# A change to a kernel

A Trainium2 kernel in raw Bass. Each change is traced through the code before it is run; then its result is given, and at the end why.

## The inputs

From the reference program:

~~~python
kernel_name = 'mk_adj_ffn_d2_adj_r2_4f2064'
~~~

The reference program's inputs, by name, type and shape:

~~~text
x: float32 [2048, 512]
adj: float32 [2048, 2048]
L0_gnn_W_seq: float32 [512, 512]
L0_gnn_a1: float32 [32]
L0_gnn_a2: float32 [32]
L0_gnn_W_out: float32 [512, 512]
L0_gnn_b_out: float32 [512]
L0_ffn_gate_w: float32 [512, 8]
L0_ffn_w_gate: float32 [8, 512, 384]
L0_ffn_w_up: float32 [8, 512, 384]
L0_ffn_w_down: float32 [8, 384, 512]
L1_ffn_Wr: float32 [512, 8]
L1_ffn_br: float32 [8]
L1_ffn_W1: float32 [8, 512, 2048]
L1_ffn_b1: float32 [8, 2048]
L1_ffn_W2: float32 [8, 2048, 512]
L1_ffn_b2: float32 [8, 512]
~~~

## The kernel

This version passes the check below. Parts that the changes do not touch are left out, as marked.

~~~python
from contextlib import ExitStack
import concourse.bass as bass
from concourse import mybir
F32 = mybir.dt.float32
F32R = mybir.dt.float32r
BF16 = mybir.dt.bfloat16
FP8 = mybir.dt.float8e4
U32 = mybir.dt.uint32
I32 = mybir.dt.int32
ALU = mybir.AluOpType
ACT = mybir.ActivationFunctionType
AX = mybir.AxisListType
RMAX = bass.bass_isa.ReduceOp.max
P = 128
N = 2048
D = 512
NT = N // P
KD = D // P
H = 16
DH = D // H
C1 = DH + 1
E = 8
TOPK = 2
I0 = 384
KI = I0 // P
BR = 256
NB0 = N * TOPK // BR + E - 1
HID = 2048
CAP = N * TOPK // E
CT = CAP // P
WC = D + 2 * H
EPS = 1e-5
SLOPE = 0.2
BIG = 1e30
TIE = 64.0
FAR = 1.0e6
SENT = 16 * NT * TOPK
START = 3
def rounds(eng, total, period, step, tail=2, head=0):
# ... lines 40 to 50 left out
GROUPS = [slice(0, 2), slice(2, 4)] + FOURS[1:]
GROUP_OF = [g for g, tiles in enumerate(GROUPS) for _ in range(tiles.start, tiles.stop)]
def members(tiles):
    return range(tiles.start, tiles.stop)
class Chain:
    def __init__(self, eng, sem, passed=None):
        self.eng, self.sem, self.n, self.off, self.passed = eng, sem, 0, 0, passed
    def link(self, ins):
        self.n += 1
        ins.then_inc(self.sem, 1)
        self.hold()
    def hold(self):
        self.eng.wait_ge(self.sem, self.off + self.n)
        if self.passed is not None:
            self.eng.sem_inc(self.passed, 1)
    def loop(self, i, per_round):
        self.off = i * per_round
# ... lines 68 to 72 left out
class Ctx:
    def __init__(self, nc, stack, tag):
        self.nc, self.stack, self.tag = nc, stack, tag
    def sb(self, name, shape, dt=F32):
        return self.stack.enter_context(self.nc.sbuf_tensor(f"{self.tag}_{name}", shape, dt))
    def ps(self, name, shape, dt=F32):
        return self.stack.enter_context(self.nc.psum_tensor(f"{self.tag}_{name}", shape, dt))
    def sem(self, name):
        s = self.nc.alloc_semaphore(f"{self.tag}_{name}")
        SPENT.append(s)
        return s
# ... lines 84 to 110 left out
def newton_rsqrt(ch, out, root, value, t):
    ch.link(ch.eng.reciprocal(out, root))
    ch.link(ch.eng.tensor_tensor(t, out, out, ALU.mult))
    ch.link(ch.eng.tensor_tensor(t, t, value, ALU.mult))
    ch.link(ch.eng.tensor_scalar(t, t, -0.5, 1.5, ALU.mult, ALU.add))
    ch.link(ch.eng.tensor_tensor(out, out, t, ALU.mult))
def norm_stats(nc, tag, bn, mean, rstd):
    with ExitStack() as st:
        c = Ctx(nc, st, tag)
        mv = c.sb("mv", [P, NT, 2])
        var = c.sb("var", [P, NT])
        root = c.sb("root", [P, NT])
        t = c.sb("t", [P, NT])
        ch_s, var_ready, root_ready = c.sem("chain"), c.sem("var_ready"), c.sem("root_ready")
        with nc.Block() as block:
            @block.vector
            def _(dve):
                ch = Chain(dve, ch_s)
                for n in range(NT):
                    dve.bn_aggr(mv[:, n, :], bn[:, n, :]).then_inc(ch_s, 1)
                ch.n = NT
                dve.wait_ge(ch_s, NT)
                ch.link(dve.tensor_copy(mean[:], mv[:, :, 0]))
                dve.tensor_scalar(var[:], mv[:, :, 1], EPS, None, ALU.add).then_inc(var_ready, 1)
                dve.wait_ge(root_ready, 1)
                newton_rsqrt(ch, rstd[:], root[:], var[:], t[:])
            @block.scalar
            def _(act):
                act.wait_ge(var_ready, 1)
                act.activation(root[:], var[:], ACT.Sqrt).then_inc(root_ready, 1)
# ... lines 141 to 145 left out
        mm = pe.matmul(out, al, bh, start=False, stop=(j == n - 1))
# ... lines 147 to 149 left out
    def put(item, then=()):
# ... lines 151 to 170 left out
        a_spare, prod, s1T, xn = spare[:, 0:N], spare[:, N:2 * N], spare[0:H, 2 * N:3 * N], spare[:, 3 * N:3 * N + 2 * D]
# ... lines 172 to 180 left out
        var, root, tmp = (c.sb(n, [P, NT]) for n in ("var", "root", "tmp"))
        mv = c.sb("mv", [P, NT, 2])
        diag = prod[:, 0:2 * P].bitcast(BF16).rearrange("p (t n) -> p t n", n=P)
        dif, pos = (prod[:, n * NT * H:(n + 1) * NT * H].rearrange("p (t h) -> p t h", h=H) for n in (1, 2))
# ... lines 185 to 187 left out
        xT = [c.ps(f"xT{u}", [P, KD, P]) for u in range(2)]
# ... lines 189 to 192 left out
        loaded = [c.sem(f"loaded{r}") for r in range(3)]
        cast, turned, evacuated = (c.sem(n) for n in ("cast", "turned", "evacuated"))
        varied, rooted, normed, x_turned, high, low = (
            c.sem(n) for n in ("varied", "rooted", "normed", "x_turned", "high", "low"))
        summed, copied, scored, misc_set, maxed, posed = (
            c.sem(n) for n in ("summed", "copied", "scored", "misc_set", "maxed", "posed"))
# ... lines 199 to 202 left out
        done.cast, done.turned, done.evacuated, done.summed, done.copied, done.scored = cast, turned, evacuated, summed, copied, scored
# ... lines 204 to 291 left out
            def high_part(p):
                act.wait_ge(x_turned, p + 1)
                if p >= 2:
                    act.wait_ge(summed, 2 * p - 2)
                act.copy(hi[p % 2][:], xT[p % 2][:]).then_inc(high, 1)
# ... lines 297 to 361 left out
            def low_part(p):
                dve.wait_ge(high, p + 1)
                dve.tensor_tensor(lo[p % 2][:], xT[p % 2][:], hi[p % 2][:], ALU.subtract).then_inc(low, 1)
# ... lines 365 to 436 left out
            def turn(p):
                pe.wait_ge(normed, p + 1)
                if p >= 2:
                    pe.wait_ge(low, p - 1)
                for j in range(KD):
                    mm = pe.transpose(xT[p % 2][:, j, :], xn[:, (p % 2) * D + j * P:(p % 2) * D + (j + 1) * P], k.ident[:])
                mm.then_inc(x_turned, 1)
# ... lines 444 to 488 left out
    high = upper(vals)
# ... lines 490 to 498 left out
def attention(nc, k, adj8, mask, s1_row, vals, seq, ea, eb, g, ns2, big_s2, s1_rows, tables, tags, total, rows_in, spilled, done,
              x, x_next, x_in, W_out, w_next, w_in):
    HB = NT // 2
    HW = N // 2
# ... lines 503 to 506 left out
        return sum(len(at) for at in COMPARED[:h]) + sum(j <= last for j in COMPARED[h])
# ... lines 508 to 524 left out
        high = upper(vals)
        sums = c.sb("sums", [P, HB, 2 * C1])
        num = c.sb("num", [P, HB, C1])
        acc = [c.ps(f"acc{u}", [P, HB, 256]) for u in range(2)]
# ... lines 529 to 693 left out
        def _(sp):
            for sync, _, _, _, _ in stages:
                sync(sp)
        @block.gpsimd
        def _(pool):
            for _, gpsimd, _, _, _ in stages:
                gpsimd(pool)
        @block.scalar
        def _(act):
            for _, _, scalar, _, _ in stages:
                scalar(act)
        @block.vector
        def _(dve):
            for _, _, _, vector, _ in stages:
                vector(dve)
        @block.tensor
        def _(pe):
            for _, _, _, _, tensor in stages:
                tensor(pe)
# ... lines 713 to 716 left out
    k.ident = c.sb("ident", [P, P])
    k.identb = c.sb("identb", [P, P], BF16)
    k.before = c.sb("before", [P, P], BF16)
    k.ones = c.sb("ones", [P, P], BF16)
    k.zerob = c.sb("zerob", [P, P], BF16)
    k.zeros = c.sb("zeros", [P, D])
    k.expert_id = c.sb("expert_id", [P, E])
# ... lines 724 to 732 left out
        bias = c.sb("bias", [P, D])
# ... lines 734 to 740 left out
        xT = [c.ps(f"xT{u}", [P, KD, P]) for u in range(2)]
        out = [c.ps(f"out{u}", [P, D]) for u in range(2)]
        loaded, w_split, w_high = c.sem("loaded"), c.sem("w_split"), c.sem("w_high")
# ... lines 744 to 747 left out
        turned, high, low, summed = c.sem("turned"), c.sem("high"), c.sem("low"), c.sem("summed")
        staged, biased, negated, exped, added = c.sem("staged"), c.sem("biased"), c.sem("negated"), c.sem("exped"), c.sem("added")
        with nc.Block() as block:
            @block.sync
            def _(sp):
                sp.dma_start(bias[:], b_out.rearrange("(a d) -> a d", a=1).to_broadcast([P, D])).then_inc(loaded, 16)
# ... lines 754 to 774 left out
                def high_part(t, u):
                    act.wait_ge(turned, START + t + 1)
                    act.wait_ge(summed, START + t - 1)
                    act.copy(hi[u][:], xT[u][:]).then_inc(high, 1)
# ... lines 779 to 800 left out
                def low_part(t, u):
                    dve.wait_ge(high, t + 1)
                    dve.tensor_tensor(lo[u][:], xT[u][:], hi[u][:], ALU.subtract).then_inc(low, 1)
# ... lines 804 to 842 left out
                def turn(t, u):
                    pe.wait_ge(staged, t + 1)
                    for j in range(KD):
                        mm = pe.transpose(xT[u][:, j, :], tile[:, u, j * P:(j + 1) * P], k.ident[:])
                    mm.then_inc(turned, 1)
# ... lines 848 to 859 left out
def route(nc, k, tag, x_sb, mean, rstd, W_r, b_r, xn, put_at, get_from, weight, block_expert, table=None, spill=None, tag_of=None):
    capped = block_expert is None
    NG = len(GROUPS)
    G = max(g.stop - g.start for g in GROUPS)
# ... lines 864 to 866 left out
        bias = c.sb("bias", [P, E])
        xT = [c.sb(f"xT{u}", [P, KD, G, P]) for u in range(2)]
        lgT = c.sb("lgT", [E, NT, P])
        logits = c.sb("logits", [P, NT, E])
        best = c.sb("best", [P, NT, 8])
        best_id = c.sb("best_id", [P, NT, 8], U32)
        chosen = c.sb("chosen", [P, NT, TOPK])
        hot = [c.sb(f"hot{q}", [P, NT, E]) for q in range(TOPK)]
        sel = c.sb("sel", [P, NT, E], BF16)
        gap = c.sb("gap", [P, NT])
        tail = c.sb("tail", [P, NT])
        before_tile = c.sb("before_tile", [P, NT + 1, E])
        pos = c.sb("pos", [P, NT, E])
        keep = c.sb("keep", [P, NT, E])
# ... lines 881 to 886 left out
        slot = c.sb("slot", [P, TOPK, NT])
        kept = c.sb("kept", [P, TOPK, NT])
        far = c.sb("far", [P, TOPK, NT])
        xT_ps = [c.ps(f"xT_ps{u}", [P, KD, P]) for u in range(2)]
        lgT_ps = [c.ps(f"lgT_ps{u}", [E, G, P]) for u in range(2)]
        lg_ps = c.ps("lg_ps", [P, NT, E])
        rank_ps = c.ps("rank_ps", [P, NT, E])
        total_ps = c.ps("total_ps", [P, NT, E])
        loaded, stored, normed, turned, copied, scored, score_kept, backed = (
            c.sem(x) for x in ("loaded", "stored", "normed", "turned", "copied", "scored", "score_kept", "backed"))
        chosen_s, ranked, placed, put, gapped, exped, ch_s = (
            c.sem(x) for x in ("chosen", "ranked", "placed", "put", "gapped", "exped", "chain"))
# ... lines 899 to 902 left out
            def _(sp):
                sp.dma_start(w[:], W_r.rearrange("(k p) e -> p k e", p=P)).then_inc(loaded, 16)
                if b_r is not None:
                    sp.dma_start(bias[:], b_r.rearrange("(a d) -> a d", a=1).to_broadcast([P, E])).then_inc(loaded, 16)
                if spill is not None:
                    for q in range(4):
                        sp.dma_start(spill[512 * q:512 * q + 512, :].rearrange("(t p) d -> p t d", p=P),
                                     x_sb[:, 4 * q:4 * q + 4, :]).then_inc(stored, 16)
                    sp.wait_ge(stored, 64)
            if capped:
                @block.gpsimd
                def _(pool):
                    for q in range(TOPK):
                        pool.iota(tag_of[:, q, :, 0], pattern=[[P, NT]], base=0, channel_multiplier=1,
                                  allow_small_or_imprecise_dtypes=True).then_inc(token_set, 1)
                    for g in range(NG):
                        pool.wait_ge(placed, g + 1)
                        dispatch(pool, xn, put_at, table, put, members(GROUPS[g]))
                    pool.wait_ge(token_set, TOPK)
                    pool.wait_ge(tagged, 1)
                    pool.wait_ge(put, SENT)
            @block.scalar
            def _(act):
                def keep_scores(g):
                    act.wait_ge(scored, g + 1)
                    act.copy(lgT[:, GROUPS[g], :], lgT_ps[g % 2][:, 0:len(members(GROUPS[g])), :]).then_inc(score_kept, 1)
# ... lines 929 to 941 left out
                def turn(g):
                    for n in members(GROUPS[g]):
                        pe.wait_ge(normed, n + 1)
                        if n >= 2:
                            pe.wait_ge(copied, n - 1)
                        for j in range(KD):
                            mm = pe.transpose(xT_ps[n % 2][:, j, :], xn[:, n, j * P:(j + 1) * P], k.ident[:])
                        mm.then_inc(turned, 1)
                def score(g):
                    pe.wait_ge(copied, GROUPS[g].stop)
                    if g >= 2:
                        pe.wait_ge(score_kept, g - 1)
                    for j in range(KD):
                        mm = pe.matmul(lgT_ps[g % 2][:, 0:len(members(GROUPS[g])), :], w[:, j, :], xT[g % 2][:, j, 0:len(members(GROUPS[g])), :], start=(j == 0), stop=(j == KD - 1))
                    mm.then_inc(scored, 1)
                def rank(g):
                    pe.wait_ge(chosen_s, g + 1)
                    tiles = GROUPS[g]
                    pe.matmul(rank_ps[:, tiles, :], k.before[:], sel[:, tiles, :], start=True, stop=True)
                    pe.matmul(total_ps[:, tiles, :], k.ones[:], sel[:, tiles, :], start=True, stop=True).then_inc(ranked, 1)
                def turn_back(g):
                    pe.wait_ge(score_kept, g + 1)
                    for n in members(GROUPS[g]):
                        mm = pe.transpose(lg_ps[:, n, :], lgT[:, n, :], k.ident[0:E, 0:E])
                    mm.then_inc(backed, 1)
# ... lines 967 to 982 left out
                def spread(row, n):
                    return row.rearrange("p (a e) -> p a e", a=1).to_broadcast([P, n, E])
# ... lines 985 to 1006 left out
                def rank(g):
                    tiles = GROUPS[g]
                    dve.wait_ge(ranked, g + 1)
                    for n in members(GROUPS[g]):
                        ch.link(dve.tensor_tensor(before_tile[:, n + 1, :], before_tile[:, n, :], total_ps[:, n, :], ALU.add))
                    ch.link(dve.tensor_tensor(pos[:, tiles, :], rank_ps[:, tiles, :], before_tile[:, tiles, :], ALU.add))
                def pick(out, values, tiles):
                    for q in range(TOPK):
                        dve.tensor_tensor(t[q][:, tiles, :], hot[q][:, tiles, :], values[:, tiles, :], ALU.mult).then_inc(ch_s, 1)
                    ch.n += TOPK
                    ch.hold()
                    for q in range(TOPK):
                        dve.tensor_reduce(out[:, q, tiles], t[q][:, tiles, :], AX.X, ALU.add).then_inc(ch_s, 1)
                    ch.n += TOPK
                    ch.hold()
# ... lines 1022 to 1062 left out
def dispatch(pool, xn, put_at, table, put, tiles):
    for n in tiles:
        for q in range(TOPK):
            pool.indirect_dma_start(out=table, out_offset=bass.IndirectOffsetOnAxis(ap=put_at[:, q, n:n + 1], axis=0),
                                    in_=xn[:, n, :], in_offset=None, bounds_check=table.shape[0] - 1,
                                    oob_is_err=False).then_inc(put, 16)
def gather_rows(pool, table, get_from, y, got, added, tiles):
    R = len(got)
# ... lines 1071 to 1076 left out
def add_rows(dve, tile, y, got, added, weight, x_sb):
    R = len(got)
# ... lines 1079 to 1085 left out
def experts_gated(nc, k, block_expert, xn, put_at, table, w_gate, w_up, w_down, returned):
    SB = BR // P
# ... lines 1088 to 1099 left out
        xT_ps = c.ps("xT_ps", [P, KD, BR])
        up_ps = [c.ps(f"up_ps{m}", [P, 2, BR]) for m in range(KI)]
        y_ps = [c.ps(f"y_ps{s}", [P, D]) for s in range(SB)]
        put = c.sem("put")
        w_in = [c.sem(f"w_in{r}") for r in range(2)]
        x_in = [c.sem(f"x_in{r}") for r in range(2)]
        stored = [c.sem(f"stored{s}") for s in range(SB)]
        w_high, w_low, turned, x_high, x_split, up, gated, hidden, h_high, h_split, down, evac = (
            c.sem(n) for n in ("w_high", "w_low", "turned", "x_high", "x_split", "up", "gated", "hidden",
                               "h_high", "h_split", "down", "evac"))
# ... lines 1110 to 1153 left out
            def _(pool):
                dispatch(pool, xn, put_at, table, put, range(NT))
                pool.wait_ge(put, SENT)
# ... lines 1157 to 1259 left out
def graph_product(nc, tag, adjT_dram, adj, src, gather, degree, z_hi, z_lo, out, bn):
    HB = NT // 2
    HW = N // 2
    R = 4
    RY = 8
    with ExitStack() as st:
        c = Ctx(nc, st, tag)
        a = c.sb("a", [P, R, HW])
        at = c.sb("at", [P, R, HW], FP8)
        s = [c.sb(f"s{r}", [P, HW], F32R) for r in range(R)]
        acc = [c.ps(f"acc{b}", [P, D]) for b in range(HB)]
        loaded = [c.sem(f"loaded{r}") for r in range(R)]
        built, used, summed, read, stats = (c.sem(n) for n in ("built", "used", "summed", "read", "stats"))
        made, high, low, kept = (c.sem(n) for n in ("made", "high", "low", "kept"))
        if gather is not None:
            table, get_from, weight = gather
# ... lines 1276 to 1278 left out
            half_dinv, z_scale, mean, var, root, rstd, t = (
# ... lines 1280 to 1282 left out
            mv = c.sb("mv", [P, NT, 2])
            got = [c.sem(f"got{r}") for r in range(RY)]
            added, varied, rooted, ch_s = (c.sem(n) for n in ("added", "varied", "rooted", "chain"))
        def z_tile(j):
            return z[:, j % R, :] if gather is not None else src[:, j, :]
        with nc.Block() as block:
            @block.sync
            def _(sp):
                for half in range(2):
                    for j in range(NT):
                        if half or j >= R:
                            sp.wait_ge(built, half * NT + j - R + 1)
                        cols = slice(half * HW, (half + 1) * HW)
                        sp.dma_start(at[:, j % R, :], adjT_dram[j * P:(j + 1) * P, cols]).then_inc(loaded[j % R], 16)
                        if gather is not None:
                            sp.dma_start(a[:, j % R, :], adj[j * P:(j + 1) * P, cols]).then_inc(loaded[j % R], 16)
# ... lines 1299 to 1308 left out
                def _(pool):
                    for g in range(len(FOURS) + 1):
                        if g < len(FOURS):
                            gather_rows(pool, table, get_from, y, got, added, members(FOURS[g]))
                        for j in members(FOURS[g - 1]) if g else ():
                            build(pool, 0, j)
                    for j in range(NT):
                        build(pool, 1, j)
            @block.vector
            def _(dve):
# ... lines 1319 to 1324 left out
                def finish(half):
# ... lines 1326 to 1343 left out
                else:
# ... lines 1345 to 1353 left out
                    dve.tensor_scalar(half_dinv[:], dinv[:], 0.5, None, ALU.mult).then_inc(dinv_ready, 1)
                    dve.wait_ge(dinv_ready, 1)
                    for g, tiles in enumerate(FOURS):
                        for n in members(FOURS[g]):
                            add_rows(dve, n, y, got, added, weight, src)
                            dve.wait_ge(added, TOPK * n + TOPK)
                            ch.link(dve.bn_stats(bn[:, n, :], src[:, n, :]))
                        for n in members(FOURS[g]):
                            dve.bn_aggr(mv[:, n, :], bn[:, n, :]).then_inc(ch_s, 1)
                        ch.n += len(members(FOURS[g]))
                        ch.hold()
                        dve.tensor_scalar(var[:, tiles], mv[:, tiles, 1], EPS, None, ALU.add).then_inc(varied, 1)
                        ch.link(dve.tensor_copy(mean[:, tiles], mv[:, tiles, 0]))
                        dve.wait_ge(rooted, g + 1)
# ... lines 1368 to 1373 left out
                    dve.wait_ge(kept, NT)
# ... lines 1375 to 1377 left out
            def _(act):
                if gather is not None:
                    act.wait_ge(deg_ready, 1)
                    act.activation(root[:], deg[:], ACT.Sqrt).then_inc(deg_rooted, 1)
                    act.wait_ge(dinv_ready, 1)
                for j in range(NT):
                    if gather is not None:
                        if j % 4 == 0:
                            tiles = FOURS[j // 4]
                            act.wait_ge(varied, j // 4 + 1)
                            act.activation(root[:, tiles], var[:, tiles], ACT.Sqrt).then_inc(rooted, 1)
                        act.wait_ge(made, j + 1)
                    act.copy(z_hi[:, j, :], z_tile(j)).then_inc(high, 1)
                    if gather is not None:
                        act.activation(out[:, j, :], z_tile(j), ACT.Copy, scale=dinv[:, j:j + 1]).then_inc(kept, 1)
# ... lines 1393 to 1398 left out
            def _(pe):
                pe.sem_inc(used, R)
                pe.sem_inc(read, HB)
                with pe.Fori(0, 2) as half:
                    for j in range(NT):
                        pe.wait_ge(built, half * NT + j + 1)
                        pe.wait_ge(low, j + 1)
                        for b in range(HB):
                            if j == 0:
                                pe.wait_ge(read, half * HB + b + 1)
                            lhs = s[j % R][:, b * P:(b + 1) * P]
                            pe.matmul(acc[b][:], lhs, z_hi[:, j, :], start=(j == 0), stop=False)
                            mm = pe.matmul(acc[b][:], lhs, z_lo[:, j, :], start=False, stop=(j == NT - 1))
                            if j == NT - 1:
                                mm.then_inc(summed, 1)
                        if j < NT - 1:
# ... lines 1415 to 1420 stand in the diff
    R = 4
    with ExitStack() as st:
        c = Ctx(nc, st, "moe1")
        raw = c.sb("raw", [P, R, KD, 512])
        w_hi = [c.sb(f"w_hi{u}", [P, KD, 512], F32R) for u in range(2)]
        w_lo = [c.sb(f"w_lo{u}", [P, KD, 512], F32R) for u in range(2)]
        x = c.sb("x", [P, CT, D])
        x_hi = c.sb("x_hi", [P, KD, CAP], F32R)
        x_lo = c.sb("x_lo", [P, KD, CAP], F32R)
        hf = c.sb("hf", [P, 2, CAP])
        h_hi = [c.sb(f"h_hi{m}", [P, CAP], F32R) for m in range(HID // P)]
        h_lo = [c.sb(f"h_lo{m}", [P, CAP], F32R) for m in range(HID // P)]
        b1_rows = c.sb("b1_rows", [P, P])
        b1_col = c.sb("b1_col", [P, E, HID // P])
        b2_row = c.sb("b2_row", [P, D])
        y = c.sb("y", [P, CT, D])
        base = c.sb("base", [P, CT, D])
        tag = c.sb("tag", [P, 2, CT, 2])
        token = c.sb("token", [P, 2, CT], U32)
        xT_ps = [c.ps(f"xT_ps{u}", [P, CAP]) for u in range(2)]
        h_ps = [c.ps(f"h_ps{u}", [P, CAP]) for u in range(2)]
        y_ps = [c.ps(f"y_ps{s}", [P, D]) for s in range(CT)]
# ... lines 1443 to 1445 left out
        turned, x_high, x_low, b1_turned, b1_ready = (c.sem(n) for n in ("turned", "x_high", "x_low", "b1_turned", "b1_ready"))
# ... lines 1447 to 1449 left out
        told, tag_in, token_ready, biased, added, copied, base_in, based, final = (
            c.sem(n) for n in ("told", "tag_in", "token_ready", "biased", "added", "copied", "base_in", "based", "final"))
        with nc.Block() as block:
            @block.sync
            def _(sp):
                sp.dma_start(b1_rows[:], b1.rearrange("e (m p) -> (e m) p", p=P)).then_inc(b1_in, 16)
                def chunk(e, n):
                    src = W1[bass.ds(e, 1), :, n * 512:(n + 1) * 512] if n < NC else \
                        W2[bass.ds(e, 1), (n - NC) * 512:(n - NC + 1) * 512, :]
                    sp.dma_start(raw[:, n % R], src.rearrange("a (k p) i -> p (a k) i", p=P)).then_inc(raw_in[n % R], 16)
                def rows(e):
                    sp.dma_start(x[:], table[bass.ds(e * CAP, CAP), :].rearrange("(s p) d -> p s d", p=P)).then_inc(x_in, 16)
# ... lines 1462 to 1465 left out
                with sp.Fori(0, E - 1) as e:
                    for n in range(R, 2 * NC):
                        sp.wait_ge(w_low, 2 * NC * e + n - R + 1)
                        sp.sem_inc(passed_s, 1)
                        chunk(e, n)
                    sp.wait_ge(turned, KD * (e + 1))
                    sp.sem_inc(passed_s, 1)
                    rows(e + 1)
                    for n in range(R):
                        sp.wait_ge(w_low, 2 * NC * e + 2 * NC + n - R + 1)
                        sp.sem_inc(passed_s, 1)
                        chunk(e + 1, n)
                for n in range(R, 2 * NC):
# ... lines 1479 to 1483 left out
                    sp.dma_start(out[512 * q:512 * q + 512, :].rearrange("(p t) d -> p (t d)", p=P),
                                 total[512 * q:512 * q + 512, :].rearrange("(p t) d -> p (t d)", p=P)).then_inc(copied, 16)
                sp.wait_ge(copied, 64)
                sp.wait_ge(final, 16 * CT)
            @block.tensor
            def _(pe):
# ... lines 1490 to 1495 left out
                def turn_rows(e):
                    pe.wait_ge(x_in, 16 * (e + 1))
                    for j in range(KD):
                        if j >= 2:
                            pe.wait_ge(x_low, KD * e + j - 1)
                        for s in range(CT):
                            mm = pe.transpose(xT_ps[j % 2][:, s * P:(s + 1) * P], x[:, s, j * P:(j + 1) * P], k.ident[:])
                        mm.then_inc(turned, 1)
                def up_chunk(e, n):
                    pe.wait_ge(w_low, 2 * NC * e + n + 1)
                    for m in range(MC):
                        pe.wait_ge(act_done, (HID // P) * e + n * MC + m + 1)
                        cols = slice(m * P, (m + 1) * P)
                        mm = three_pass(pe, h_ps[m % 2][:], [(w_hi[n % 2][:, j, cols], w_lo[n % 2][:, j, cols],
                                                             x_hi[:, j, :], x_lo[:, j, :]) for j in range(KD)])
                        mm.then_inc(up, 1)
                def last_chunk():
                    e, n = E - 1, NC - 1
                    pe.wait_ge(w_low, 2 * NC * e + NC + n + 1)
                    for s in range(CT):
                        for m in range(MC):
                            pe.wait_ge(h_low, START + (HID // P) * e + n * MC + m + 1)
                            for q, (a, b) in enumerate(((h_hi, w_hi), (h_hi, w_lo), (h_lo, w_hi))):
                                mm = pe.matmul(y_ps[s][:], a[n * MC + m][:, s * P:(s + 1) * P], b[(NC + n) % 2][:, m, :],
                                               start=False, stop=(m == MC - 1 and q == 2))
                        mm.then_inc(down, 1)
                def down_chunk(e, n):
                    pe.wait_ge(w_low, 2 * NC * e + NC + n + 1)
                    for m in range(MC):
                        pe.wait_ge(h_low, START + (HID // P) * e + n * MC + m + 1)
                        for s in range(CT):
                            if n == 0 and m == 0:
                                pe.wait_ge(y_done, START + CT * e)
                            for q, (a, b) in enumerate(((h_hi, w_hi), (h_hi, w_lo), (h_lo, w_hi))):
                                mm = pe.matmul(y_ps[s][:], a[n * MC + m][:, s * P:(s + 1) * P], b[(NC + n) % 2][:, m, :],
# ... lines 1531 to 1589 left out
            def _(dve):
# ... lines 1591 to 1606 left out
                def finish(e):
                    dve.wait_ge(down, NC * (e + 1))
                    dve.wait_ge(b2_in, 16 * (e + 1))
                    dve.wait_ge(added, 16 * CT * e)
                    for s in range(CT):
                        dve.tensor_tensor(y[:, s, :], y_ps[s][:], b2_row[:], ALU.add).then_inc(biased, 1)
                    for s in range(CT):
                        dve.wait_ge(biased, CT * e + s + 1)
                        dve.tensor_scalar(y[:, s, :], y[:, s, :], tag[:, e % 2, s, 1:2], None, ALU.mult).then_inc(y_done, 1)
# ... lines 1616 to 1651 left out
            def _(pool):
# ... lines 1653 to 1658 left out
                for e in range(E):
# ... lines 1660 to 1667 left out
                    for s in range(CT):
# ... lines 1669 to 1671 left out
                        pool.indirect_dma_start(out=total, out_offset=bass.IndirectOffsetOnAxis(ap=token[:, e % 2, s:s + 1], axis=0),
                                                in_=y[:, s, :], in_offset=None, compute_op=ALU.add).then_inc(added, 16)
# ... lines 1674 to 1679 left out
                pool.wait_ge(copied, 64)
                for s in range(CT):
                    pool.wait_ge(y_done, START + CT * (E - 1) + s + 1)
                    pool.indirect_dma_start(out=out, out_offset=bass.IndirectOffsetOnAxis(ap=token[:, (E - 1) % 2, s:s + 1], axis=0),
                                            in_=y[:, s, :], in_offset=None, bounds_check=N - 1, oob_is_err=False).then_inc(final, 16)
def graph_moe_kernel(nc, x, adj, W_seq, a1, a2, W_out, b_out, gate_w, w_gate, w_up, w_down, Wr, br, W1, b1, W2, b2, out):
    rows0, rows1 = NB0 * BR, E * CAP
    def scratch(name, shape):
        return nc.dram_tensor(name, shape, F32, kind="Internal").ap()
    s1_rows = scratch("s1_rows", [H, N])
    sent0, back0 = scratch("sent0", [rows0, D]), scratch("back0", [rows0, D])
    sent1, tags1 = scratch("sent1", [rows1, D]), scratch("tags1", [rows1, 2])
    total = scratch("total", [N + P, D])
    SPENT.clear()
    adjT_dram = nc.dram_tensor("adjT_dram", [N, N], FP8, kind="Internal").ap()
    with ExitStack() as st:
        c = Ctx(nc, st, "all")
        k = make_constants(nc, c)
        mean, rstd, rowsum, colsum = (c.sb(n, [P, NT]) for n in ("mean", "rstd", "rowsum", "colsum"))
        isolated = c.sb("isolated", [P, NT])
        bn = c.sb("bn", [P, NT, 6])
        put_at, get_from = c.sb("put_at", [P, TOPK, NT], U32), c.sb("get_from", [P, TOPK, NT], U32)
        weight, tag = c.sb("weight", [P, TOPK, NT]), c.sb("tag", [P, TOPK, NT, 2])
        constants(nc, k)
        with ExitStack() as st1:
            c1 = Ctx(nc, st1, "one")
            seq = c1.sb("seq", [P, NT, H, C1])
            x_sb, block_expert = c1.sb("x", [P, NT, D]), c1.sb("block_expert", [P, NB0], I32)
            rows = seq[:].rearrange("p t h c -> p t (h c)")[:, :, 0:D]
            with ExitStack() as st2:
# ... lines 1710 to 1716 left out
                with ExitStack() as st3:
                    c3 = Ctx(nc, st3, "heads")
                    mask = [x_sb[:].rearrange("p t d -> p (t d)").bitcast(FP8).rearrange("p (t n) -> p t n", n=N),
                            c3.sb("mask1", [P, NT, N], FP8)]
# ... lines 1721 to 1723 left out
                    with ExitStack() as st4:
                        s1, s2 = (Ctx(nc, st4, "first").sb(n, [P, NT, H]) for n in ("s1", "s2"))
                        first = front(nc, k, adj, x, W_seq, a1, a2, seq, rowsum, isolated, mean, rstd, bn, adj8, mask, s1_row, vals,
                                      s1, s2, ea, eb, g, ns2, big_s2, s1_rows, adjT_dram, rows_in, spilled, done)
                    then = attention(nc, k, adj8, mask, s1_row, vals, seq, ea, eb, g, ns2, big_s2, s1_rows, [sent0, sent1], tags1,
                                     total, rows_in, spilled, done, x, x_sb, x_in, W_out, w_out, w_in)
                    run_stages(nc, (first, then))
                recycle(nc)
                project_out(nc, k, seq, w_out, w_in, b_out, x_sb, x_in, bn, adj8, isolated, colsum)
            with ExitStack() as st2:
                c2 = Ctx(nc, st2, "two")
                SPENT.extend((x_in, w_in))
                norm_stats(nc, "norm1", bn, mean, rstd)
                xn = rows
                route(nc, k, "route0", x_sb, mean, rstd, gate_w, None, xn, put_at, get_from, weight, block_expert)
                experts_gated(nc, k, block_expert, xn, put_at, sent0, w_gate, w_up, w_down, back0)
                recycle(nc)
                with ExitStack() as st3:
# ... lines 1742 to 1751 stand in the diff
        'L0_ffn_w_gate', 'L0_ffn_w_up', 'L0_ffn_w_down', 'L1_ffn_Wr', 'L1_ffn_br', 'L1_ffn_W1', 'L1_ffn_b1',
        'L1_ffn_W2', 'L1_ffn_b2']
_OUTS = [((2048, 512), 'float32')]
def kernel(**inputs):
    import numpy as _np
    import concourse.bacc as _bacc
    from concourse import mybir as _mybir
    from concourse.bass_utils import run_bass_kernel_spmd as _run
    nc = _bacc.Bacc("TRN2", target_bir_lowering=False, num_devices=1)
    arrays, args = {}, []
    for name in _INS:
        a = _np.ascontiguousarray(inputs[name])
        arrays[f"in_{name}_dram"] = a
        args.append(nc.dram_tensor(f"in_{name}_dram", a.shape, _mybir.dt.from_np(a.dtype), kind="ExternalInput").ap())
    for i, (shape, dtype) in enumerate(_OUTS):
# ... lines 1767 to 1772 left out
~~~

## The check

Each version is built for the chip and then run in the instruction-level simulator with its race detector on. The run must end, and the outputs must be finite and agree with the reference within bounds. A version can fail by a data race, a semaphore race, a deadlock, NaN or inf, wrong values, a read of memory that it has not written, or a refusal by the build. The simulator fills memory that was never written with NaN and refuses most reads of bytes that still belong to an earlier tile.

## Change 1, to the kernel above

~~~diff
--- before.py
+++ after.py
@@ -1415,6 +1415,273 @@
                             mm.then_inc(used, 1)
                     pe.wait_ge(summed, half * HB + HB)
                     pe.sem_inc(used, 1)
+PARTS = 4
+TAKEN = [slice(0, 4), slice(4, 8), slice(8, 11), slice(11, 13), slice(13, 15), slice(15, 16)]
+TAKEN_OF = [g for g, tiles in enumerate(TAKEN) for _ in range(tiles.start, tiles.stop)]
+TURN_AT = [20, 36, 47, 55, 62, 66]
+SCORE_AT = [25, 41, 51, 58, 64, 67]
+BACK_AT = [27, 43, 53, 60, 65, 69]
+RANK_AT = [30, 46, 56, 62, 68, 70]
+def product_route(nc, k, adjT_dram, src, x_sb, z_hi, z_lo, W_r, b_r, xn, put_at, table, spill, tag_of):
+    R = 3
+    RS = 2
+    NG = len(TAKEN)
+    with ExitStack() as st:
+        c = Ctx(nc, st, "prod")
+        at = c.sb("at", [P, NT, N], FP8)
+        s = [c.sb(f"s{r}", [P, NT, P], F32R) for r in range(RS)]
+        w = c.sb("w", [P, KD, E])
+        bias = c.sb("bias", [P, E])
+        G = max(g.stop - g.start for g in TAKEN)
+        xT = c.sb("xT", [P, KD, G, P])
+        lgT = c.sb("lgT", [E, 2, G, P])
+        small = {n: c.sb(n, [P, NT, E]) for n in ("logits", "best", "hot0", "hot1", "pos", "keep", "t0", "t1")}
+        logits, best, pos, keep = (small[n] for n in ("logits", "best", "pos", "keep"))
+        hot, t = [small["hot0"], small["hot1"]], [small["t0"], small["t1"]]
+        best_id = c.sb("best_id", [P, NT, 8], U32)
+        chosen = c.sb("chosen", [P, NT, TOPK])
+        sel = c.sb("sel", [P, NT, E], BF16)
+        gap, tail, mean, rstd, var, root, tn = (c.sb(n, [P, NT]) for n in ("gap", "tail", "mean", "rstd", "var", "root", "tn"))
+        bn, mv = c.sb("bn", [P, NT, 6]), c.sb("mv", [P, NT, 2])
+        before_tile = c.sb("before_tile", [P, NT + 1, E])
+        first_slot = c.sb("first_slot", [P, E])
+        slot, kept, far, weight = (c.sb(n, [P, TOPK, NT]) for n in ("slot", "kept", "far", "weight"))
+        acc = [c.ps(f"acc{r}", [P, D]) for r in range(R)]
+        xT_ps = [c.ps(f"xT_ps{u}", [P, KD, P]) for u in range(2)]
+        lgT_ps = [c.ps(f"lgT_ps{u}", [E, G, P]) for u in range(2)]
+        lg_ps, rank_ps, total_ps = (c.ps(n, [P, NT, E]) for n in ("lg_ps", "rank_ps", "total_ps"))
+        at_in, loaded, stored, built, high, low, summed, finished = (
+            c.sem(n) for n in ("at_in", "loaded", "stored", "built", "high", "low", "summed", "finished"))
+        varied, rooted, normed, turned, copied, scored, score_kept, backed = (
+            c.sem(n) for n in ("varied", "rooted", "normed", "turned", "copied", "scored", "score_kept", "backed"))
+        chosen_s, ranked, placed, put, gapped, exped, tagged, token_set, ch_s = (
+            c.sem(n) for n in ("chosen_s", "ranked", "placed", "put", "gapped", "exped", "tagged", "token_set", "chain"))
+        with nc.Block() as block:
+            @block.sync
+            def _(sp):
+                for q in range(4):
+                    sp.dma_start(at[:, :, 512 * q:512 * q + 512],
+                                 adjT_dram[:, 512 * q:512 * q + 512].rearrange("(t p) n -> p t n", p=P)).then_inc(at_in, 16)
+                    if q:
+                        continue
+                    sp.dma_start(w[:], W_r.rearrange("(k p) e -> p k e", p=P)).then_inc(loaded, 16)
+                    sp.dma_start(bias[:], b_r.rearrange("(a d) -> a d", a=1).to_broadcast([P, E])).then_inc(loaded, 16)
+                    sp.wait_ge(at_in, 16)
+                for tiles in TAKEN:
+                    sp.wait_ge(finished, tiles.stop)
+                    sp.dma_start(spill[P * tiles.start:P * tiles.stop, :].rearrange("(t p) d -> p t d", p=P),
+                                 x_sb[:, tiles, :]).then_inc(stored, 16)
+                sp.wait_ge(stored, 16 * NG)
+            @block.gpsimd
+            def _(pool):
+                for q in range(TOPK):
+                    pool.iota(tag_of[:, q, :, 0], pattern=[[P, NT]], base=0, channel_multiplier=1,
+                              allow_small_or_imprecise_dtypes=True).then_inc(token_set, 1)
+                for g in range(NG):
+                    pool.wait_ge(placed, g + 1)
+                    dispatch(pool, xn, put_at, table, put, members(TAKEN[g]))
+                pool.wait_ge(token_set, TOPK)
+                pool.wait_ge(tagged, 1)
+                pool.wait_ge(put, SENT)
+            @block.scalar
+            def _(act):
+                def high_part(j):
+                    act.copy(z_hi[:, j, :], src[:, j, :]).then_inc(high, 1)
+                def strip(b):
+                    if b >= RS:
+                        act.wait_ge(summed, b - RS + 1)
+                    act.wait_ge(at_in, 16 * (b // 4 + 1))
+                    act.activation(s[b % RS][:], at[:, :, b * P:(b + 1) * P], ACT.Copy, scale=-1.0).then_inc(built, 1)
+                def take_root(g):
+                    act.wait_ge(varied, g + 1)
+                    act.activation(root[:, TAKEN[g]], var[:, TAKEN[g]], ACT.Sqrt).then_inc(rooted, 1)
+                def keep_turned(n):
+                    g = TAKEN_OF[n]
+                    act.wait_ge(turned, n + 1)
+                    if g:
+                        act.wait_ge(scored, g)
+                    act.copy(xT[:, :, n - TAKEN[g].start, :], xT_ps[n % 2][:]).then_inc(copied, 1)
+                def keep_scores(g):
+                    act.wait_ge(scored, g + 1)
+                    if g >= 2:
+                        act.wait_ge(backed, g - 1)
+                    act.copy(lgT[:, g % 2, 0:len(members(TAKEN[g])), :], lgT_ps[g % 2][:, 0:len(members(TAKEN[g])), :]).then_inc(score_kept, 1)
+                for j in range(NT):
+                    high_part(j)
+                    if j in (6, 9):
+                        strip((6, 9).index(j))
+                for at_slot in range(PARTS, RANK_AT[-1] + 1):
+                    if at_slot % PARTS == 0 and at_slot // PARTS + RS - 1 < NT:
+                        strip(at_slot // PARTS + RS - 1)
+                    for g in range(NG):
+                        n = TAKEN[g].start + at_slot - TURN_AT[g]
+                        if at_slot == PARTS * TAKEN[g].stop:
+                            take_root(g)
+                        if n in members(TAKEN[g]):
+                            keep_turned(n)
+                        if at_slot == SCORE_AT[g]:
+                            keep_scores(g)
+                act.wait_ge(gapped, 1)
+                act.activation(tail[:], gap[:], ACT.Exp).then_inc(exped, 1)
+            @block.tensor
+            def _(pe):
+                pe.sem_inc(finished, R)
+                def product(b, j):
+                    if j == 0:
+                        pe.wait_ge(built, b + 1)
+                        pe.wait_ge(finished, b + 1)
+                    lhs = s[b % RS][:, j, :]
+                    pe.matmul(acc[b % R][:], lhs, z_hi[:, j, :], start=(j == 0), stop=False)
+                    mm = pe.matmul(acc[b % R][:], lhs, z_lo[:, j, :], start=False, stop=(j == NT - 1))
+                    if j == NT - 1:
+                        mm.then_inc(summed, 1)
+                def turn(n):
+                    pe.wait_ge(normed, n + 1)
+                    if n >= 2:
+                        pe.wait_ge(copied, n - 1)
+                    for j in range(KD):
+                        mm = pe.transpose(xT_ps[n % 2][:, j, :], xn[:, n, j * P:(j + 1) * P], k.ident[:])
+                    mm.then_inc(turned, 1)
+                def score(g):
+                    pe.wait_ge(copied, TAKEN[g].stop)
+                    if g >= 2:
+                        pe.wait_ge(score_kept, g - 1)
+                    n = len(members(TAKEN[g]))
+                    for j in range(KD):
+                        mm = pe.matmul(lgT_ps[g % 2][:, 0:n, :], w[:, j, :], xT[:, j, 0:n, :], start=(j == 0), stop=(j == KD - 1))
+                    mm.then_inc(scored, 1)
+                def turn_back(g):
+                    pe.wait_ge(score_kept, g + 1)
+                    for n in members(TAKEN[g]):
+                        mm = pe.transpose(lg_ps[:, n, :], lgT[:, g % 2, n - TAKEN[g].start, :], k.ident[0:E, 0:E])
+                    mm.then_inc(backed, 1)
+                def rank(g):
+                    pe.wait_ge(chosen_s, g + 1)
+                    tiles = TAKEN[g]
+                    pe.matmul(rank_ps[:, tiles, :], k.before[:], sel[:, tiles, :], start=True, stop=True)
+                    pe.matmul(total_ps[:, tiles, :], k.ones[:], sel[:, tiles, :], start=True, stop=True).then_inc(ranked, 1)
+                def beside(at_slot):
+                    for g in range(NG):
+                        n = TAKEN[g].start + at_slot - TURN_AT[g]
+                        if at_slot == RANK_AT[g]:
+                            rank(g)
+                        if at_slot == BACK_AT[g]:
+                            turn_back(g)
+                        if at_slot == SCORE_AT[g]:
+                            score(g)
+                        if n in members(TAKEN[g]):
+                            turn(n)
+                for j in range(NT):
+                    pe.wait_ge(low, j + 1)
+                    for b in range(2):
+                        product(b, j)
+                pe.wait_ge(loaded, 32)
+                for b in range(2, NT):
+                    for j in range(NT):
+                        product(b, j)
+                        if j % (NT // PARTS) == NT // PARTS - 1:
+                            beside(PARTS * b + j // (NT // PARTS))
+                for at_slot in range(PARTS * NT, RANK_AT[-1] + 1):
+                    beside(at_slot)
+            @block.vector
+            def _(dve):
+                ch = Chain(dve, ch_s)
+                ch.link(dve.memset(before_tile[:, 0, :], 0.0))
+                ch.link(dve.tensor_scalar(first_slot[:], k.expert_id[:], float(CAP), None, ALU.mult))
+                def spread(row, n):
+                    return row.rearrange("p (a e) -> p a e", a=1).to_broadcast([P, n, E])
+                def low_part(j):
+                    dve.wait_ge(high, j + 1)
+                    dve.tensor_tensor(z_lo[:, j, :], src[:, j, :], z_hi[:, j, :], ALU.subtract).then_inc(low, 1)
+                def finish(b):
+                    dve.wait_ge(summed, b + 1)
+                    dve.tensor_tensor(x_sb[:, b, :], acc[b % R][:], x_sb[:, b, :], ALU.add).then_inc(finished, 1)
+                    dve.wait_ge(finished, R + b + 1)
+                    ch.link(dve.bn_stats(bn[:, b, :], x_sb[:, b, :]))
+                    ch.link(dve.bn_aggr(mv[:, b, :], bn[:, b, :]))
+                def normalize(g):
+                    tiles = TAKEN[g]
+                    dve.tensor_scalar(var[:, tiles], mv[:, tiles, 1], EPS, None, ALU.add).then_inc(varied, 1)
+                    ch.link(dve.tensor_copy(mean[:, tiles], mv[:, tiles, 0]))
+                    dve.wait_ge(rooted, g + 1)
+                    newton_rsqrt(ch, rstd[:, tiles], root[:, tiles], var[:, tiles], tn[:, tiles])
+                    for n in members(tiles):
+                        dve.tensor_scalar(xn[:, n, :], x_sb[:, n, :], mean[:, n:n + 1], rstd[:, n:n + 1],
+                                          ALU.subtract, ALU.mult).then_inc(normed, 1)
+                def choose(g):
+                    tiles, n = TAKEN[g], len(members(TAKEN[g]))
+                    dve.wait_ge(backed, g + 1)
+                    ch.link(dve.tensor_tensor(logits[:, tiles, :], lg_ps[:, tiles, :], spread(bias[:], n), ALU.add))
+                    for m in members(tiles):
+                        dve.max(best[:, m, :], logits[:, m, :]).then_inc(ch_s, 1)
+                    ch.n += n
+                    ch.hold()
+                    for m in members(tiles):
+                        dve.max_index(best_id[:, m, :], best[:, m, :], logits[:, m, :]).then_inc(ch_s, 1)
+                    ch.n += n
+                    ch.hold()
+                    ch.link(dve.tensor_copy(chosen[:, tiles, :], best_id[:, tiles, 0:TOPK]))
+                    for q in range(TOPK):
+                        dve.tensor_tensor(hot[q][:, tiles, :], spread(k.expert_id[:], n),
+                                          chosen[:, tiles, q:q + 1].to_broadcast([P, n, E]), ALU.is_equal).then_inc(ch_s, 1)
+                    ch.n += TOPK
+                    ch.hold()
+                    dve.tensor_tensor(sel[:, tiles, :], hot[0][:, tiles, :], hot[1][:, tiles, :], ALU.add).then_inc(chosen_s, 1)
+                def pick(out, values, tiles):
+                    for q in range(TOPK):
+                        dve.tensor_tensor(t[q][:, tiles, :], hot[q][:, tiles, :], values[:, tiles, :], ALU.mult).then_inc(ch_s, 1)
+                    ch.n += TOPK
+                    ch.hold()
+                    for q in range(TOPK):
+                        dve.tensor_reduce(out[:, q, tiles], t[q][:, tiles, :], AX.X, ALU.add).then_inc(ch_s, 1)
+                    ch.n += TOPK
+                    ch.hold()
+                def place(g):
+                    tiles, n = TAKEN[g], len(members(TAKEN[g]))
+                    dve.wait_ge(ranked, g + 1)
+                    for m in members(tiles):
+                        ch.link(dve.tensor_tensor(before_tile[:, m + 1, :], before_tile[:, m, :], total_ps[:, m, :], ALU.add))
+                    ch.link(dve.tensor_tensor(pos[:, tiles, :], rank_ps[:, tiles, :], before_tile[:, tiles, :], ALU.add))
+                    ch.link(dve.tensor_scalar(keep[:, tiles, :], pos[:, tiles, :], float(CAP), None, ALU.is_lt))
+                    pick(kept, keep, tiles)
+                    ch.link(dve.tensor_tensor(pos[:, tiles, :], pos[:, tiles, :], spread(first_slot[:], n), ALU.add))
+                    pick(slot, pos, tiles)
+                    ch.link(dve.tensor_tensor(slot[:, :, tiles], slot[:, :, tiles], kept[:, :, tiles], ALU.mult))
+                    ch.link(dve.tensor_scalar(far[:, :, tiles], kept[:, :, tiles], -FAR, FAR, ALU.mult, ALU.add))
+                    ch.link(dve.tensor_tensor(far[:, :, tiles], far[:, :, tiles], slot[:, :, tiles], ALU.add))
+                    dve.tensor_copy(put_at[:, :, tiles], far[:, :, tiles]).then_inc(placed, 1)
+                for j in range(NT):
+                    low_part(j)
+                dve.wait_ge(low, NT)
+                dve.wait_ge(loaded, 32)
+                for b in range(NT):
+                    finish(b)
+                    if b + 1 == TAKEN[TAKEN_OF[b]].stop:
+                        normalize(TAKEN_OF[b])
+                    if b == 6:
+                        choose(0)
+                    if b == 7:
+                        place(0)
+                    if b == 10:
+                        choose(1)
+                    if b == 11:
+                        place(1)
+                    if b == 12:
+                        choose(2)
+                    if b == 13:
+                        place(2)
+                    if b == 14:
+                        choose(3)
+                        place(3)
+                for g in (4, 5):
+                    choose(g)
+                    place(g)
+                dve.tensor_tensor(gap[:], best[:, :, 1], best[:, :, 0], ALU.subtract).then_inc(gapped, 1)
+                dve.wait_ge(exped, 1)
+                ch.link(dve.tensor_scalar(gap[:], tail[:], 1.0, None, ALU.add))
+                ch.link(dve.reciprocal(weight[:, 0, :], gap[:]))
+                ch.link(dve.tensor_tensor(weight[:, 1, :], weight[:, 0, :], tail[:], ALU.mult))
+                dve.tensor_tensor(tag_of[:, :, :, 1], weight[:], kept[:], ALU.mult).then_inc(tagged, 1)
 def experts_mlp(nc, k, table, put_at, tag_of, tags, W1, b1, W2, b2, total, out):
     MC = D // P
     NC = HID // 512
@@ -1742,10 +2009,7 @@
                     c3 = Ctx(nc, st3, "diffuse")
                     z_hi, z_lo = c3.sb("z_hi", [P, NT, D], F32R), c3.sb("z_lo", [P, NT, D], F32R)
                     graph_product(nc, "sym", adjT_dram, adj, x_sb, (back0, get_from, weight), (rowsum, colsum), z_hi, z_lo, rows, bn)
-                    graph_product(nc, "prod", adjT_dram, None, rows, None, None, z_hi, z_lo, x_sb, bn)
-                norm_stats(nc, "norm3", bn, mean, rstd)
-                route(nc, k, "route1", x_sb, mean, rstd, Wr, br, xn, put_at, get_from, weight, None, table=sent1,
-                      spill=total, tag_of=tag)
+                    product_route(nc, k, adjT_dram, rows, x_sb, z_hi, z_lo, Wr, br, xn, put_at, sent1, total, tag)
         recycle(nc)
         experts_mlp(nc, k, sent1, put_at, tag, tags1, W1, b1, W2, b2, total, out)
 _INS = ['x', 'adj', 'L0_gnn_W_seq', 'L0_gnn_a1', 'L0_gnn_a2', 'L0_gnn_W_out', 'L0_gnn_b_out', 'L0_ffn_gate_w',
~~~

### Trace

1. The diff in order.
 - Hunk 1 adds `PARTS`, `TAKEN` and the slot tables `TURN_AT`, `SCORE_AT`, `BACK_AT`, `RANK_AT`.
 - Hunk 1 adds `product_route`. SBUF: `at`, `s[2]`, `xT`, `lgT` and the routing tables. PSUM: `acc[3]`, `xT_ps[2]`, `lgT_ps[2]`, `lg_ps`, `rank_ps`, `total_ps`. Semaphores: `at_in`, `loaded`, `stored`, `built`, `finished` and others.
 - Hunk 2 replaces the second `graph_product`, `norm_stats` and `route` by one call, with `rows` as both `src` and `xn`.

2. SBUF space. `at` takes 32 KiB, the two `s` 16, `xT` 8, `lgT` 4, and the eight `small` tensors 4. Outside it `z_hi` and `z_lo` take 64, `seq` 33 and `x` 32. That is 193 KiB, and constants and small tables add some 8. The Trainium skill's SBUF page gives about 208 usable, so it fits with more than 5 KiB to spare.

3. PSUM space. `acc` fills 3 banks, `xT_ps` 2, and `lgT_ps` 2 (4*128*4 = 2048 bytes each). The last three tensors are 16*8*4 = 512 bytes each, 1536 together. Packed, they share the eighth bank. Padded, they would need ten banks in all. The printed lines do not show the allocator's rounding, though `R = 3` fits the packed reading exactly.

4. `src` and `xn` alias. Does `normalize(0)` overwrite `rows` before its split? Vector runs all 16 `low_part`, each after `high >= j + 1`, then waits `low >= 16`. Scalar's reads of `src` are complete by then. Closed.

5. The strips and `s`. Strips 0 and 1 are made after `high_part(6)` and `high_part(9)`. Strip 2 comes at slot 4 and waits `summed >= 1` before overwriting `s[0]`. Strip 15 comes at slot 56 and waits `summed >= 14`, so product 13 is complete. The readers wait `built >= b + 1`. Closed.

6. The accumulators. `finished` starts at 3. Product 3 waits `finished >= 4`, so `finish(0)` has read `acc[0]`. Product 15 waits 16, which is `finish(12)`, the previous user of `acc[0]`. Closed.

7. Does the slot table deadlock?
 - Group 0: `normalize(0)` needs `summed` 4 (slot 15) and the root at slot 16. Turns run at 20 to 23, score at 25, back at 27. `choose(0)` follows `finish(6)`, whose product ends at 27. `rank(0)` at 30 waits for it, and `place(0)` follows `finish(7)` at 31.
 - Group 2: `choose(2)` at b = 12 waits for back at 53, inside product 13, which needs only `finish(10)`. `rank(2)` at 56 is inside product 14, which needs `finish(11)`.
 - Group 3: `choose(3)` at b = 14 waits for back at 60. `rank(3)` at 62 is still inside product 15. `place(3)` follows, then `finish(15)`.
 - Groups 4 and 5: back 65, rank 68, back 69, rank 70. Scalar at slot 64 does `keep_scores(4)` and then root 5, which `turn(15)` at 66 needs. No cycle.

8. Single-buffered `xT`. `keep_turned(4)` waits `scored >= 1`, so score 0 has read it. `lgT` slot 0 is rewritten for group 2 after `backed >= 1`. `lgT_ps[0]` is rewritten after `score_kept >= 1`. Closed.

9. The `at` loads. For q = 0, SP issues the column load, then `w` and `bias`, then waits `at_in >= 16`. For q = 1, 2, 3 the body issues a load with `.then_inc(at_in, 16)` and hits `continue`, so three loads are in flight together on one semaphore. Is any intermediate value waited on? Scalar executes `act.wait_ge(at_in, 16 * (b // 4 + 1))`: 16 for b = 0..3, 32 for b = 4..7, 48 for b = 8..11, 64 for b = 12..15.

10. Test the value 16. Only q = 0 can reach it, because SP holds the other loads until it has landed, so strips 0 to 3 are sound. Test 32: increments from q = 1, 2 and 3 may all contribute. The skill's DMA page says that completion is not FIFO per issuing engine, and that two DMAs in flight sharing one semaphore can fill each other's count. So 32 may be met by parts of q = 1, 2 and 3 while columns 512 to 1023 are still landing.

11. Is there another order that closes it? Strip 4 at slot 12 also waits `summed >= 3`, which depends on strip 2 and hence only on the first load. `loaded >= 32` covers `w` and `bias`. SP's later waits are on `finished` and `stored`. Nothing waits 64 before strip 4. The value 48 has the same fault with q = 2 and 3, and above 16 only 64 is unambiguous. The finding stands: the wait can be met by different increments, and the strip's read of `at` is then unordered with the load's write.

12. The shared PSUM bank, if packed. `turn_back(1)` at slot 43 waits `score_kept >= 2`, which follows `normalize(1)` alone. Product 10 waits only for `finish(7)`. `place(0)` reads `rank_ps` and `total_ps` after both of these on Vector, so nothing orders it before the write to `lg_ps`. On one bank that is a possible conflict. It depends on the allocator, so it ranks lower.

13. Routing data. `before_tile[0]` and `first_slot` are written through the chain first. `chosen`, `hot`, `kept` and `far` each pass a `ch.hold()` before use. The spill waits for `finished >= tiles.stop`, although the counter starts at 3. For tiles 0..3 it waits 4, which is `finish(0)` alone, so SP may read `x_sb` tiles 1 to 3 while Vector is still adding into them. The final group waits 16, reached at `finish(12)`, while tile 15 is written by `finish(15)`.

14. Check that offset. PE executes `pe.sem_inc(finished, R)`, and Vector itself waits `R + b + 1` for tile b. SP's wait lacks the R, so rows of `x_sb` are spilled to DRAM with nothing ordering them after their `finish`. For tile 15, product 15 itself also waits only for 16, so the spill can run while it is still being formed. This is a certain unordered read and write, and stale rows could reach `total`.

15. Weighing. Two faults are firm: the spill waits short by R (steps 13 and 14), a data race on `x_sb`, and the shared `at_in` (steps 9 to 11), a semaphore race. In time, strip 4's wait for 32 comes at slot 12, with its loads possibly long complete. The first spill wait is met after `finish(0)`, about slot 8, and the DMA's read of tiles 1 to 3 then overlaps `finish(1)` onward on practically every schedule. The data race is met first and does not depend on DMA luck. The forecast is a data race, with the semaphore race second.

Verdict before the run: it fails with a data race (chance of passing: 4 in 100).

### Result

The version was refused by the build.

~~~text
AssertionError: ran out of PSUM while allocating tensor prod_rank_ps (dt.float32[128, 16, 8])
  line 2012, in graph_moe_kernel: product_route(nc, k, adjT_dram, rows, x_sb, z_hi, z_lo, Wr, br, xn, put_at, sent1, total, tag)
  line 1452, in product_route: lg_ps, rank_ps, total_ps = (c.ps(n, [P, NT, E]) for n in ("lg_ps", "rank_ps", "total_ps"))
  line 1452, in <genexpr>: lg_ps, rank_ps, total_ps = (c.ps(n, [P, NT, E]) for n in ("lg_ps", "rank_ps", "total_ps"))
  line 79, in ps: return self.stack.enter_context(self.nc.psum_tensor(f"{self.tag}_{name}", shape, dt))
~~~

## Trying a fix

The build had no PSUM left at `prod_rank_ps`. Before it, `acc` takes three banks, `xT_ps` two, `lgT_ps` two (4 * 128 * 4 = 2048 bytes each) and the 512-byte `lg_ps` the eighth. So small tensors get whole banks; step 3's padded count of ten applies, two too many. The new generator line, added to seven full banks, set it off. A repair must save two banks. `rank_ps` and `total_ps` can share one: `rank(g + 1)` waits for a `choose` that follows `place(g)`. One `lgT_ps` suffices when `score(g)` waits for `score_kept >= g`. Both keep `R = 3`. The refusal also hid the two firm faults of steps 9 to 14, mended here: `finished` lacks R in the spill wait, and the `at_in` loads overlap.

~~~diff
--- before.py
+++ after.py
@@ -1449,6 +1449,8 @@
         acc = [c.ps(f"acc{r}", [P, D]) for r in range(R)]
         xT_ps = [c.ps(f"xT_ps{u}", [P, KD, P]) for u in range(2)]
-        lgT_ps = [c.ps(f"lgT_ps{u}", [E, G, P]) for u in range(2)]
-        lg_ps, rank_ps, total_ps = (c.ps(n, [P, NT, E]) for n in ("lg_ps", "rank_ps", "total_ps"))
+        lgT_ps = c.ps("lgT_ps", [E, G, P])
+        lg_ps = c.ps("lg_ps", [P, NT, E])
+        both_ps = c.ps("both_ps", [P, 2 * NT, E])
+        rank_ps, total_ps = both_ps[:, 0:NT, :], both_ps[:, NT:2 * NT, :]
         at_in, loaded, stored, built, high, low, summed, finished = (
             c.sem(n) for n in ("at_in", "loaded", "stored", "built", "high", "low", "summed", "finished"))
@@ -1464,4 +1466,5 @@
                                  adjT_dram[:, 512 * q:512 * q + 512].rearrange("(t p) n -> p t n", p=P)).then_inc(at_in, 16)
                     if q:
+                        sp.wait_ge(at_in, 16 * (q + 1))
                         continue
                     sp.dma_start(w[:], W_r.rearrange("(k p) e -> p k e", p=P)).then_inc(loaded, 16)
@@ -1469,5 +1472,5 @@
                     sp.wait_ge(at_in, 16)
                 for tiles in TAKEN:
-                    sp.wait_ge(finished, tiles.stop)
+                    sp.wait_ge(finished, R + tiles.stop)
                     sp.dma_start(spill[P * tiles.start:P * tiles.stop, :].rearrange("(t p) d -> p t d", p=P),
                                  x_sb[:, tiles, :]).then_inc(stored, 16)
@@ -1506,5 +1509,5 @@
                     if g >= 2:
                         act.wait_ge(backed, g - 1)
-                    act.copy(lgT[:, g % 2, 0:len(members(TAKEN[g])), :], lgT_ps[g % 2][:, 0:len(members(TAKEN[g])), :]).then_inc(score_kept, 1)
+                    act.copy(lgT[:, g % 2, 0:len(members(TAKEN[g])), :], lgT_ps[:, 0:len(members(TAKEN[g])), :]).then_inc(score_kept, 1)
                 for j in range(NT):
                     high_part(j)
@@ -1545,9 +1548,9 @@
                 def score(g):
                     pe.wait_ge(copied, TAKEN[g].stop)
-                    if g >= 2:
-                        pe.wait_ge(score_kept, g - 1)
+                    if g:
+                        pe.wait_ge(score_kept, g)
                     n = len(members(TAKEN[g]))
                     for j in range(KD):
-                        mm = pe.matmul(lgT_ps[g % 2][:, 0:n, :], w[:, j, :], xT[:, j, 0:n, :], start=(j == 0), stop=(j == KD - 1))
+                        mm = pe.matmul(lgT_ps[:, 0:n, :], w[:, j, :], xT[:, j, 0:n, :], start=(j == 0), stop=(j == KD - 1))
                     mm.then_inc(scored, 1)
                 def turn_back(g):
~~~

PSUM now takes 3 + 2 + 1 + 1 + 1 = 8 banks, the shared tensor using 1024 bytes. The new score wait adds no cycle: Scalar runs `keep_scores(g - 1)` before the last `keep_turned` of group g, which `score(g)` awaits already. `finished` ends at 19, as the last spill wait needs, and each `at_in` count is unambiguous. What remains is a fault in new code that never ran, or in left-out lines. Chance of passing: 77 in 100.

The patched version passed the check.

The run confirms that the padded count fits once two banks are saved; it was not run on a chip. The patch cures the fault for the check. It gives up the second `lgT_ps` buffer and the overlap of the last three `at` loads; one semaphore for each load would have kept that overlap. The spill wait and the `at_in` waits went in together with the PSUM edits, so no run proves either alone.

## Why change 1 failed

The deciding rule is that each PSUM tensor here starts a bank of its own, however small. It follows from the refusal together with the eight banks of 2 KiB that the Trainium skill's PSUM page gives, since packed the three small tensors would have fitted the last one. Before the change, `route` asked for 7 banks even when padded, and nothing else printed exceeded eight, so the rounding never showed.

On a chip. The build refuses this version, so no program exists and nothing reaches a chip.

The trace in hindsight. Step 3 counted both readings, 8 banks packed and 10 padded. It then let the choice of `R = 3` stand as a hint for the packed one and closed without a finding, and the last step dropped the question.

Printed code did not settle the question: the passing `route` has two `xT_ps`, two `lgT_ps` and three small tensors, 7 banks when each has its own and 5 when the small ones are packed, so it fits either way. The trace should have carried the padded count as an open risk of refusal. Ranking also went wrong, since a refusal by the build comes before any race.

The two faults that the trace called firm are visible in the code, but the failing version never ran, so no message bears them out. `sp.wait_ge(finished, tiles.stop)` lacks the initial R, and three loads in flight share `at_in`. The patched version mends both.

Step 12's bank conflict could not arise with separate banks. In the patched version `lg_ps` still has its own bank. `rank_ps` and `total_ps` share one, and each `rank(g + 1)` waits for a `choose(g + 1)` that Vector runs after `place(g)` has read them.

To carry over. When a change adds PSUM tensors to a raw kernel, count each separate tensor that is allocated at the same time as at least one whole 2 KiB bank, however small it is, and settle a total above 8 before tracing any race.
